# A change to a kernel

A Trainium2 kernel in Tile for eight cores. Each change is traced through the code before it is run; then its result is given, and at the end why.

## The inputs

From the reference program:

~~~python
kernel_name = 'mk_adaln_ffn_d2_seqx_r8_296993'
~~~

The reference program's inputs, by name, type and shape, before any split over the cores:

~~~text
x: bfloat16 [32, 32, 512]
cond_128: bfloat16 [32, 128]
fside_S_0: bfloat16 [32]
L0_cond_weight: bfloat16 [32, 8, 9]
L0_cond_c_weight: bfloat16 [32, 128]
L0_ffn_w_gate: bfloat16 [8, 170, 64]
L0_ffn_w_up: bfloat16 [8, 170, 64]
L0_ffn_w_down: bfloat16 [8, 64, 170]
L1_cond_W0: bfloat16 [128, 128]
L1_cond_b0: bfloat16 [128]
L1_cond_W1: bfloat16 [128, 128]
L1_cond_b1: bfloat16 [128]
L1_cond_W2: bfloat16 [128, 8]
L1_cond_b2: bfloat16 [8]
L1_cond_weight: bfloat16 [8, 32, 32, 1]
L1_cond_bias_k: bfloat16 [8, 32]
L1_ffn_gate_w: bfloat16 [32, 512]
L1_ffn_expert_w: bfloat16 [32, 512, 512]
L1_ffn_expert_b: bfloat16 [32, 512]
~~~

## The kernel

This version passes the check below.

~~~python
import numpy as np
import ml_dtypes
from concourse import bass, mybir
from concourse.kernels.custom_comms.operand import get_peer_info
from concourse.libnrt import PhysicalAddress
F32 = mybir.dt.float32
BF = mybir.dt.bfloat16
U32 = mybir.dt.uint32
I32 = mybir.dt.int32
AF = mybir.ActivationFunctionType
ALU = mybir.AluOpType
AX = mybir.AxisListType
ET = mybir.EngineType
GROUPS = [list(range(8))]
CAP = 32
NW = 8 * 170 * 64
def input_shard_spec():
    ax = ("core_a", "core_b", "hbm")
    pair = ("core_a", "core_b")
    return {
        "x": (ax, None, None),
        "cond_128": (ax, None),
        "L0_ffn_w_gate": (pair, "hbm", None),
        "L0_ffn_w_up": (pair, "hbm", None),
        "L0_ffn_w_down": (pair, None, "hbm"),
    }
def _signs():
    tr = [(1, 2, 3), (1, 4, 5), (1, 7, 6), (2, 4, 6), (2, 5, 7), (3, 4, 7), (3, 6, 5)]
    s = np.zeros((8, 8), np.float32)
    s[0, :] = 1.0
    for i in range(1, 8):
        s[i, i] = 1.0
        s[i, 0] = -1.0
    for a, b, c in tr:
        for p, q, r in ((a, b, c), (b, c, a), (c, a, b)):
            s[q, r] = 1.0
            s[p, r] = -1.0
    return s
S = _signs()
def _variants():
    out = []
    for a in range(4):
        pats, idx = [], []
        for k in range(8):
            p = (S[2 * a, k], S[2 * a + 1, k])
            if p not in pats:
                pats.append(p)
            idx.append(pats.index(p))
        out.append((pats, idx))
    return out
VAR = _variants()
_COLS = {}
def _pack(name, parts):
    at, cols = 0, []
    for n, v in parts.items():
        v = np.asarray(v, np.float32)
        _COLS[n] = (name, at, at + v.shape[1])
        at += v.shape[1]
        cols.append(v)
    return np.concatenate(cols, 1).astype(ml_dtypes.bfloat16)
def _consts():
    p = np.arange(128)
    sg = np.zeros((128, 16))
    for a in range(4):
        for v, (s0, s1) in enumerate(VAR[a][0]):
            sg[:64, a * 4 + v] = s0
            sg[64:, a * 4 + v] = s1
    second = {
        "sgn": sg,
        "pm": np.broadcast_to(np.array([-1.0, 1.0, -1.0, 1.0])[None, :], (128, 4)),
        "m32": p[:, None] // 32 == np.arange(4)[None, :],
        "dI": p[:, None] % 32 == np.arange(32)[None, :],
        "io0": np.broadcast_to(np.arange(0, 32)[None, :], (128, 32)),
        "io1": np.broadcast_to(np.arange(1, 33)[None, :], (128, 32)),
    }
    third = {"krep": np.arange(8)[:, None] == np.arange(256)[None, :] // 32}
    return _pack("c2", second), _pack("c3", third)
def _down_blocks(i, kap):
    j0 = i & 1
    want = [(j0, S[i, 2 * kap]), (1 - j0, S[i, 2 * kap + 1])]
    have = [(0, 1), (1, 1), (0, -1), (1, -1), (0, 1), (1, 1), (0, -1)]
    for f in range(7):
        for l in range(f + 1, 7):
            if have[f] == want[0] and have[l] == want[1]:
                return f, l + 1, l - f
    raise AssertionError
def kernel(tc, ins, outs):
    nc = tc.nc
    out = outs[0]
    V, A, G, T, SY = nc.vector, nc.scalar, nc.gpsimd, nc.tensor, nc.sync
    c2, c3 = _consts()
    t2 = nc.inline_tensor(c2, name="consts2")
    t3 = nc.inline_tensor(c3, name="consts3")
    tz = nc.inline_tensor(np.zeros((128, 3584), ml_dtypes.bfloat16), name="zeros")
    with tc.sbuf_pool(name="sb", bufs=1) as sb, tc.psum_pool(name="ps", bufs=8) as ps:
        def pt(shape=(128, 512), dt=F32):
            return ps.tile(list(shape), dt, name="pt", tag="pt")
        def ptb():
            return pt((128, 1024), BF)
        def st(shape, dt=BF, name=None):
            return sb.tile(list(shape), dt, name=name)
        C2 = st([128, c2.shape[1]], name="C2")
        C3 = st([8, c3.shape[1]], name="C3")
        tiles = {"c2": C2, "c3": C3}
        K = {n: tiles[w][:, a:b] for n, (w, a, b) in _COLS.items()}
        wgu = st([85, 2, 3, 64], name="wgu")
        wd = st([128, 85], name="wd")
        xp = st([128, 520], name="xp")
        wcv = st([8, 32, 9], name="wcv")
        cd = st([4, 128], name="cd")
        ccw = st([32, 128], name="ccw")
        fs = st([1, 32], name="fs")
        W0 = st([128, 128], name="W0")
        W1 = st([128, 128], name="W1")
        W2 = st([128, 8], name="W2")
        b0 = st([1, 128], name="b0")
        b1 = st([1, 128], name="b1")
        b2 = st([1, 8], name="b2")
        wc = st([128, 2, 32], name="wc")
        bk = st([8, 32], name="bk")
        gw = st([32, 512], name="gw")
        eb = st([32, 512], name="eb")
        SY.dma_start(out=wgu[:, 0, 0:2, :], in_=ins["L0_ffn_w_gate"].rearrange("j o d -> o j d"))
        A.dma_start(out=wgu[:, 1, 0:2, :], in_=ins["L0_ffn_w_up"].rearrange("j o d -> o j d"))
        SY.dma_start(out=wd[:], in_=ins["L0_ffn_w_down"].rearrange("j d h -> (j d) h"))
        A.dma_start(out=wcv[:], in_=ins["L0_cond_weight"].rearrange("o c t -> c o t"))
        SY.dma_start(out=cd[:], in_=ins["cond_128"][:, :])
        SY.dma_start(out=ccw[:], in_=ins["L0_cond_c_weight"][:, :])
        SY.dma_start(out=fs[:], in_=ins["fside_S_0"][:].unsqueeze(0))
        SY.dma_start(out=W0[:], in_=ins["L1_cond_W0"][:, :])
        SY.dma_start(out=b0[:], in_=ins["L1_cond_b0"][:].unsqueeze(0))
        SY.dma_start(out=xp[:, 4:516], in_=ins["x"].rearrange("n c l -> (n c) l"))
        SY.dma_start(out=W1[:], in_=ins["L1_cond_W1"][:, :])
        SY.dma_start(out=b1[:], in_=ins["L1_cond_b1"][:].unsqueeze(0))
        SY.dma_start(out=C2[:], in_=t2[:, :])
        SY.dma_start(out=W2[:], in_=ins["L1_cond_W2"][:, :])
        SY.dma_start(out=b2[:], in_=ins["L1_cond_b2"][:].unsqueeze(0))
        SY.dma_start(out=C3[:], in_=t3[:, :])
        SY.dma_start(out=bk[:], in_=ins["L1_cond_bias_k"][:, :])
        SY.dma_start(out=wc[:], in_=ins["L1_cond_weight"].rearrange("(h k) o i u -> (k o) h (i u)", h=2))
        SY.dma_start(out=gw[:], in_=ins["L1_ffn_gate_w"][:, :])
        SY.dma_start(out=eb[:], in_=ins["L1_ffn_expert_b"][:, :])
        D = st([128, 8, 448], name="D")
        SY.dma_start(out=D[85:128].rearrange("p r f -> p (r f)"), in_=tz[0:43, :])
        ew = [st([128, 4, 512], name=f"ew{e}") for e in range(4)]
        pid = SY.partition_id()
        onest = st([128, 128], name="onest")
        G.memset(onest[:], 1.0)
        masks = {}
        def mask(name, rows, src, pattern, op, base, mult):
            if name not in masks:
                masks[name] = st([rows, 128], name=name)
            G.affine_select(
                out=masks[name][:], in_=src, pattern=pattern, compare_op=op, fill=0.0, base=base, channel_multiplier=mult
            )
            K[name] = masks[name][:]
        mask("ident", 128, onest[:], [[1, 128]], ALU.is_equal, 0, -1)
        mask("rep8", 8, onest[0:8, :], [[0, 16], [1, 8]], ALU.is_equal, 0, -1)
        mask("m8", 128, onest[:], [[-8, 16], [0, 8]], ALU.is_ge, 0, 1)
        mask("m8", 128, K["m8"], [[8, 16], [0, 8]], ALU.is_ge, 7, -1)
        mask("tri", 128, onest[:], [[1, 128]], ALU.is_ge, 0, -1)
        with tc.manual_schedule(engines={ET.PE, ET.Activation, ET.DVE}):
            _body(tc, nc, ins, out, locals())
def _body(tc, nc, ins, out, env):
    V, A, G, T, SY = nc.vector, nc.scalar, nc.gpsimd, nc.tensor, nc.sync
    sb, st, pt, ptb, K = env["sb"], env["st"], env["pt"], env["ptb"], env["K"]
    ident, iot0, iot1 = K["ident"], K["io0"], K["io1"]
    wgu, wd, xp, wcv = env["wgu"], env["wd"], env["xp"], env["wcv"]
    cd, ccw, fs, W0, W1, W2 = (env[n] for n in ("cd", "ccw", "fs", "W0", "W1", "W2"))
    b0, b1, b2, wc, bk, gw, eb, ew = (env[n] for n in ("b0", "b1", "b2", "wc", "bk", "gw", "eb", "ew"))
    warm = st([128, 512], name="warm")
    V.memset(warm[:], 0.0)
    halves = st([128, 128], F32, name="halves")
    V.memset(halves[:], 0.5 / NW)
    acc = st([128, 3], F32, name="acc")
    V.memset(acc[:], 0.0)
    ones = env["onest"][:]
    hT, D = st([128, 8, 2, 128], name="hT"), env["D"]
    V.memset(hT[64:128].rearrange("p k q f -> p (k q f)").bitcast(F32), 0.0)
    V.memset(xp[:, 0:4], 0.0)
    V.memset(xp[:, 516:520], 0.0)
    dum = st([128, 2], F32, name="dum")
    A.activation(dum[:, 0:1], halves[:, 0:1], AF.Gelu)
    def busy(n):
        p = pt()
        for _ in range(n):
            T.matmul(p[:], lhsT=warm[:, 0:128], rhs=warm[:], start=True, stop=True)
    busy(8)
    for m in range(2):
        V.tensor_reduce(
            acc[0:85, m : m + 1], wgu[:, m, 0:2, :].rearrange("p j d -> p (j d)"), axis=AX.X, op=ALU.add, apply_absolute_value=True
        )
    V.tensor_reduce(acc[:, 2:3], wd[:], axis=AX.X, op=ALU.add, apply_absolute_value=True)
    accs = st([128, 8, 3], F32, name="accs")
    with tc.collective(replica_groups=GROUPS, shared_outs=[accs[:]], sems=1) as cc:
        inc = cc.remote_dma_broadcast_einops(accs[:], acc[:], remote_sem=cc.sems[0], repeat="R p f -> S p R f")
        cc.wait_inc(cc.sems[0], inc, acquire=[accs[:]])
    A.copy(wgu[:, :, 2, :], wgu[:, :, 0, :])
    p = ptb()
    pv = p[:, 0 : 4 * 86].rearrange("p (g c) -> p g c", c=86)
    for m in range(2):
        for par in range(2):
            T.transpose(
                pv[:, m * 2 + par, 0:85], wgu[:, m, par : par + 2, :].rearrange("p j d -> p (j d)"), ident[0:85, 0:85]
            )
    ur = st([128, 2, 170], name="ur")
    A.copy(ur[:].rearrange("p m (g c) -> p (m g) c", c=85), pv[:, :, 0:85])
    wt = st([128, 9, 128], name="wt")
    wr = st([128, 8, 128], name="wr")
    wv = wcv[:].rearrange("c o t -> c t o")
    def conv_w(t0, n):
        p = pt()
        T.matmul(
            p[:, 0 : n * 128],
            lhsT=K["rep8"][0:8, :],
            rhs=wv[:, t0 : t0 + n, :].unsqueeze(2).to_broadcast([8, n, 4, 32]),
            start=True,
            stop=True,
        )
        return p[:, 0 : n * 128]
    def blocks(eng, t0, n, src):
        eng.tensor_tensor(
            wt[:, t0 : t0 + n, :],
            src,
            K["m8"].unsqueeze(1).to_broadcast([128, n, 128]),
            ALU.mult,
        )
    p = ptb()
    T.transpose(p[:, 0:4], cd[:], ident[0:4, 0:4])
    T.transpose(p[:, 4:36], ccw[:], ident[0:32, 0:32])
    cT = st([128, 36], name="cT")
    A.copy(cT[:], p[:, 0:36])
    cr = st([128, 4, 32], name="cr")
    G.tensor_tensor(
        cr[:],
        cT[:, 0:4].unsqueeze(2).to_broadcast([128, 4, 32]),
        cT[:, 4:36].unsqueeze(1).to_broadcast([128, 4, 32]),
        ALU.mult,
    )
    G.tensor_tensor(cr[0:1], cr[0:1], fs[:].unsqueeze(1).to_broadcast([1, 4, 32]), ALU.add)
    blocks(V, 8, 1, conv_w(8, 1).unsqueeze(1))
    p = pt()
    T.matmul(p[:, 0:24], lhsT=halves[:], rhs=accs[:].rearrange("p r f -> p (r f)"), start=True, stop=True)
    s2 = st([128, 3], F32, name="s2")
    ns2 = st([128, 3], F32, name="ns2")
    sums = p[:, 0:24].rearrange("p (r f) -> p f r", f=3)
    V.tensor_reduce(s2[:], sums, axis=AX.X, op=ALU.add)
    V.tensor_reduce(ns2[:], sums, axis=AX.X, op=ALU.add, negate=True)
    A.copy(wr[:, 0:4, :].rearrange("p t f -> p (t f)"), conv_w(0, 4))
    A.copy(wr[:, 4:8, :].rearrange("p t f -> p (t f)"), conv_w(4, 4))
    hi = st([128, 2, 170], name="hi")
    us = [st([128, 170], name=f"us{m}") for m in range(2)]
    U = st([128, 8, 340], name="U")
    for m in range(2):
        V.tensor_scalar(hi[:, m], ur[:, m], s2[:, m : m + 1], None, ALU.is_gt)
    for m in range(2):
        V.scalar_tensor_tensor(us[m][:], ur[:, m], ns2[:, m : m + 1], hi[:, m], ALU.is_lt, ALU.subtract)
    blocks(V, 0, 4, wr[:, 0:4, :])
    blocks(V, 4, 4, wr[:, 4:8, :])
    with tc.collective(replica_groups=GROUPS, shared_outs=[U[:]], sems=2) as cc:
        incs = [
            cc.remote_dma_broadcast_einops(
                U[:, :, m * 170 : m * 170 + 170], us[m][:], remote_sem=cc.sems[m], repeat="R p f -> S p R f"
            )
            for m in range(2)
        ]
        for m in range(2):
            cc.wait_inc(cc.sems[m], incs[m], acquire=[U[:, :, m * 170 : m * 170 + 170]])
    p = ptb()
    T.transpose(p[0:85, 0:128], wd[:], ident)
    dr = st([85, 128], name="dr")
    A.copy(dr[:], p[0:85, 0:128])
    xs = st([128, 4, 4, 128], name="xs")
    crf = cr[:].rearrange("p n c -> p (n c)")
    pcv = [None] * 4
    def variants(a, v0):
        nv = min(len(VAR[a][0]) - v0, 2)
        V.tensor_tensor(
            xs[:, a, v0 : v0 + nv, :],
            pcv[a][:, 0:128].unsqueeze(1).to_broadcast([128, nv, 128]),
            K["sgn"][:, a * 4 + v0 : a * 4 + v0 + nv].unsqueeze(2).to_broadcast([128, nv, 128]),
            ALU.mult,
        )
    def conv(a):
        p = pcv[a] = pt()
        for t in range(9):
            T.matmul(p[:, 0:128], lhsT=xp[:, a * 128 + t : a * 128 + t + 128], rhs=wt[:, t, :], start=(t == 0), stop=False)
        T.matmul(p[:, 0:128], lhsT=ones, rhs=crf, start=False, stop=True)
        variants(a, 0)
    p = pt()
    T.matmul(p[:, 0:4], lhsT=W0[:], rhs=cT[:, 0:4], start=True, stop=False)
    T.matmul(p[:, 0:4], lhsT=b0[:], rhs=ones[0:1, 0:4], start=False, stop=True)
    h1 = st([128, 4], name="h1")
    A.activation(h1[:], p[:, 0:4], AF.Gelu)
    busy(2)
    p = pt()
    T.matmul(p[:, 0:4], lhsT=W1[:], rhs=h1[:], start=True, stop=False)
    T.matmul(p[:, 0:4], lhsT=b1[:], rhs=ones[0:1, 0:4], start=False, stop=True)
    h2 = st([128, 4], name="h2")
    A.activation(h2[:], p[:, 0:4], AF.Gelu)
    conv(0)
    conv(1)
    p = pt()
    T.matmul(p[0:4, 0:8], lhsT=h2[:], rhs=W2[:], start=True, stop=False)
    T.matmul(p[0:4, 0:8], lhsT=ones[0:1, 0:4], rhs=b2[:], start=False, stop=True)
    sm = st([4, 8], F32, name="sm")
    sv = st([4, 4], F32, name="sv")
    V.tensor_reduce(sv[:, 0:1], p[0:4, 0:8], axis=AX.X, op=ALU.max, negate=True)
    conv(2)
    conv(3)
    A.activation(sm[:], p[0:4, 0:8], AF.Exp, bias=sv[:, 0:1], accum_out=sv[:, 1:2])
    A.activation(dum[:, 1:2], halves[:, 0:1], AF.Silu)
    nsg = st([128, 1], F32, name="nsg")
    fin = st([128, 1], F32, name="fin")
    V.tensor_scalar(nsg[:], s2[:, 0:1], -2.0, None, ALU.mult)
    for a in range(1, 4):
        variants(a, 2)
    hd = st([85, 128], name="hd")
    td = st([85, 128], name="td")
    ds = st([85, 512], name="ds")
    V.tensor_scalar(hd[:], dr[:], s2[0:85, 2:3], None, ALU.is_gt)
    V.scalar_tensor_tensor(td[:], dr[:], ns2[0:85, 2:3], hd[:], ALU.is_lt, ALU.subtract)
    G.tensor_tensor(
        ds[:].rearrange("p (v f) -> p v f", v=4),
        td[:].unsqueeze(1).to_broadcast([85, 4, 128]),
        K["pm"][0:85, :].unsqueeze(2).to_broadcast([85, 4, 128]),
        ALU.mult,
    )
    V.scalar_tensor_tensor(fin[:], s2[:, 1:2], -4.0, s2[:, 2:3], ALU.mult, ALU.mult)
    with tc.collective(replica_groups=GROUPS, shared_outs=[D[0:85]], sems=1) as cc:
        inc = cc.remote_dma_broadcast_einops(D[0:85], ds[:, 0:448], remote_sem=cc.sems[0], repeat="R p f -> S p R f")
        cc.wait_inc(cc.sems[0], inc, acquire=[D[0:85]])
    SY, pid = nc.sync, env["pid"]
    for e in range(4):
        G.tensor_copy(ew[e][0:1, 0, 0:1], D[0:1, 0, 0:1])
        SY.dma_start(
            out=ew[e][:],
            in_=ins["L1_ffn_expert_w"][bass.ds(pid * 4 + e, 1), :, :].rearrange("e (c p) d -> p (e c) d", p=128),
        )
    V.reciprocal(sv[:, 2:3], sv[:, 1:2])
    att = st([4, 8], name="att")
    V.tensor_scalar(att[:], sm[:], sv[:, 2:3], None, ALU.mult)
    h = st([128, 8, 2, 85], name="h")
    U5 = U[:].rearrange("p (b h) (m q o) -> p b h q m o", h=2, m=2, q=2)
    def gate_up(k):
        p = pt()
        for a in range(4):
            m = (2 * a) ^ k
            T.matmul(
                p[:, 0:340],
                lhsT=xs[:, a, VAR[a][1][k], :],
                rhs=U5[:, m // 2, :, m % 2],
                start=(a == 0),
                stop=(a == 3),
            )
        p4 = p[:, 0:340].rearrange("p (h m o) -> p h m o", h=2, m=2)
        sl = sb.tile([128, 2, 85], F32, name="sl", tag="sl", bufs=3)
        A.activation(sl[:], p4[:, :, 0, :], AF.Silu, scale=nsg[:, 0:1])
        V.tensor_tensor(h[:, k], p4[:, :, 1, :], sl[:], ALU.mult)
    def h_t(k):
        p = ptb()
        for q in range(2):
            T.transpose(p[0:85, q * 128 : (q + 1) * 128], h[:, k, q, :], ident)
        dst = hT[0:85, k, :, :].rearrange("p q f -> p (q f)")
        if k % 2 == 0:
            A.copy(dst, p[0:85, 0:256])
        else:
            V.tensor_copy(dst, p[0:85, 0:256])
    gate_up(0)
    gate_up(1)
    p = ptb()
    T.transpose(p[0:8, 0:4], att[:], ident[0:4, 0:4])
    attT = st([8, 4], name="attT")
    V.tensor_copy(attT[:], p[0:8, 0:4])
    gate_up(2)
    h_t(0)
    R = st([8, 4, 32], name="R")
    V.tensor_tensor(
        R[:],
        attT[:].unsqueeze(2).to_broadcast([8, 4, 32]),
        bk[:].unsqueeze(1).to_broadcast([8, 4, 32]),
        ALU.mult,
    )
    Rm = R[:].rearrange("p n o -> p (n o)")
    p = pt()
    for hf in range(2):
        T.matmul(p[:, hf * 4 : hf * 4 + 4], lhsT=K["krep"][:, hf * 128 : hf * 128 + 128], rhs=attT[:], start=True, stop=True)
    gate_up(3)
    E = st([128, 8, 32], name="E")
    V.tensor_tensor(
        E[:],
        p[:, 0:8].unsqueeze(2).to_broadcast([128, 8, 32]),
        K["dI"].unsqueeze(1).to_broadcast([128, 8, 32]),
        ALU.mult,
    )
    h_t(1)
    gate_up(4)
    h_t(2)
    pagg = pt()
    for hf in range(2):
        T.matmul(
            pagg[:, 0:32],
            lhsT=E[:, hf * 4 : hf * 4 + 4, :].rearrange("p n o -> p (n o)"),
            rhs=wc[:, hf, :],
            start=(hf == 0),
            stop=(hf == 1),
        )
    gate_up(5)
    BT = st([128, 4, 32], name="BT")
    V.tensor_tensor(
        BT[:],
        pagg[:, 0:32].unsqueeze(1).to_broadcast([128, 4, 32]),
        K["m32"].unsqueeze(2).to_broadcast([128, 4, 32]),
        ALU.mult,
    )
    h_t(3)
    gate_up(6)
    h_t(4)
    gT = st([128, 4, 32], name="gT")
    p = ptb()
    for c in range(4):
        T.transpose(p[:, c * 32 : c * 32 + 32], gw[:, c * 128 : (c + 1) * 128], ident[0:32, 0:32])
    T.transpose(p[:, 128:256], BT[:].rearrange("p n i -> p (n i)"), ident)
    pab = pt()
    T.matmul(pab[:, 0:1], lhsT=Rm, rhs=ones[0:8, 0:1], start=True, stop=True)
    gate_up(7)
    B = st([128, 128], name="B")
    V.tensor_copy(gT[:].rearrange("p c e -> p (c e)"), p[:, 0:128])
    V.tensor_copy(B[:], p[:, 128:256])
    Bm = B[:]
    ab = st([128, 1], F32, name="ab")
    V.tensor_copy(ab[:], pab[:, 0:1])
    h_t(5)
    every = [st([128, 7, 256], name=f"every{i}") for i in range(2)]
    for i in range(2):
        A.dma_start(out=every[i][:].rearrange("p r f -> p (r f)"), in_=env["tz"][:, 0:1792])
    D4 = D[:].rearrange("p (b h) (v f) -> p b h v f", h=2, v=7)
    accd = [pt() for _ in range(4)]
    def down(kap, i):
        f, l, stp = _down_blocks(i, kap)
        for q in range(2):
            T.matmul(
                accd[kap][:, 0:128],
                lhsT=hT[:, i, q, :],
                rhs=D4[:, (i >> 1) ^ kap, q, f:l:stp, :],
                start=(i == 0 and q == 0),
                stop=(i == 7 and q == 1),
            )
    for i in range(4):
        down(0, i)
    h_t(6)
    for i in range(4):
        down(1, i)
    for i in range(4, 6):
        down(0, i)
    h_t(7)
    for i in range(4, 6):
        down(1, i)
    down(0, 6)
    down(1, 6)
    down(0, 7)
    down(1, 7)
    x1 = st([128, 512], F32, name="x1")
    y1 = st([128, 512], F32, name="y1")
    x1b = st([128, 512], name="x1b")
    x2T = st([128, 4, 128], name="x2T")
    x2 = st([128, 512], name="x2")
    pms = [pt() for _ in range(3)]
    p2 = pt()
    for b, n in enumerate((256, 128, 128)):
        T.matmul(pms[b][:, 0:n], lhsT=ones[0:8, :], rhs=Rm.unsqueeze(1).to_broadcast([8, n // 128, 128]), start=True, stop=True)
    def resid(c):
        cs = slice(c * 128, c * 128 + 128)
        V.scalar_tensor_tensor(x1b[:, cs], accd[c][:, 0:128], fin[:, 0:1], xp[:, 4 + c * 128 : 132 + c * 128], ALU.mult, ALU.add)
    def mix(c):
        cs = slice(c * 128, c * 128 + 128)
        b, o = (0, c * 128) if c < 2 else (c - 1, 0)
        T.matmul(pms[b][:, o : o + 128], lhsT=x1b[:, cs], rhs=Bm, start=False, stop=True, skip_group_check=True)
        if c == 1:
            A.copy(x2T[:, 0:2].rearrange("p c f -> p (c f)"), pms[0][:, 0:256])
        elif c > 1:
            A.copy(x2T[:, c], pms[b][:, 0:128])
    def rest(c):
        cs = slice(c * 128, c * 128 + 128)
        A.activation(y1[:, cs], accd[c][:, 0:128], AF.Copy, scale=fin[:, 0:1])
        G.tensor_tensor(x1[:, cs], y1[:, cs], xp[:, 4 + c * 128 : 132 + c * 128], ALU.add)
    resid(0)
    resid(1)
    for i in range(8):
        down(2, i)
    mix(0)
    mix(1)
    rest(0)
    rest(1)
    resid(2)
    for i in range(8):
        down(3, i)
    mix(2)
    resid(3)
    rest(2)
    WT = [st([128, 4, 512], name=f"WT{e}") for e in range(4)]
    def expert_t(e, c2, p=None, cs=(0, 1)):
        p = ptb() if p is None else p
        for c in cs:
            for oc in range(4):
                T.transpose(
                    p[:, c * 512 + oc * 128 : c * 512 + oc * 128 + 128],
                    ew[e][:, oc, (c2 * 2 + c) * 128 : (c2 * 2 + c + 1) * 128],
                    ident,
                )
        return e, c2, p
    def expert_c(held, eng):
        e, c2, p = held
        dst = WT[e][:, c2 * 2 : c2 * 2 + 2, :].rearrange("p c f -> p (c f)")
        if eng is A:
            A.copy(dst, p[:])
        else:
            eng.tensor_copy(dst, p[:])
    T.matmul(p2[:, 0:384], lhsT=Bm, rhs=x1b[:, 0:384], start=True, stop=True)
    p0 = ptb()
    expert_t(0, 0, p0, (0,))
    mix(3)
    pl = pt()
    for c in range(4):
        if c == 3:
            held = expert_t(0, 0, p0, (1,))
        T.matmul(pl[:, 0:32], lhsT=x2T[:, c, :], rhs=gT[:, c, :], start=(c == 0), stop=(c == 3))
    T.matmul(p2[:, 384:512], lhsT=Bm, rhs=x1b[:, 384:512], start=True, stop=True, skip_group_check=True)
    expert_c(held, A)
    A.activation(x2[:], p2[:], AF.Identity, bias=ab[:, 0:1])
    expert_c(expert_t(0, 1), A)
    rest(3)
    mx = st([128, 8], F32, name="mx")
    mi = st([128, 8], U32, name="mi")
    V.max(mx[:], pl[:, 0:32])
    V.max_index(mi[:], mx[:], pl[:, 0:32])
    oe = st([128, 2, 32], name="oe")
    V.tensor_tensor(
        oe[:],
        iot0.unsqueeze(1).to_broadcast([128, 2, 32]),
        mi[:, 0:2].unsqueeze(2).to_broadcast([128, 2, 32]),
        ALU.is_equal,
    )
    p0 = ptb()
    expert_t(1, 0, p0, (0,))
    pp = pt()
    T.matmul(pp[:, 0:32], lhsT=K["tri"], rhs=oe[:, 0, :], start=True, stop=False)
    T.matmul(pp[:, 0:32], lhsT=K["tri"], rhs=oe[:, 1, :], start=False, stop=True)
    held = [expert_t(1, 0, p0, (1,)), expert_t(1, 1)]
    p0 = ptb()
    expert_t(2, 0, p0, (0,))
    msk = st([128, 32], name="msk")
    V.tensor_tensor(msk[:], oe[:, 0, :], oe[:, 1, :], ALU.add)
    pos = st([128, 32], name="pos")
    V.tensor_tensor(pos[:], pp[:, 0:32], msk[:], ALU.mult)
    P = st([128, 2, 8, 2, CAP], name="P")
    posv = pos[:].rearrange("p (s h e) -> p h s e", h=2, e=2)
    def slots(eng, hf):
        eng.tensor_tensor(
            P[:, hf],
            iot1.unsqueeze(1).unsqueeze(1).to_broadcast([128, 8, 2, CAP]),
            posv[:, hf].unsqueeze(3).to_broadcast([128, 8, 2, CAP]),
            ALU.is_equal,
        )
    kmx = st([128, 8], F32, name="kmx")
    slots(V, 0)
    G.tensor_tensor(
        P[:, 1],
        iot1.unsqueeze(1).unsqueeze(1).to_broadcast([128, 8, 2, CAP]),
        posv[:, 1].unsqueeze(3).to_broadcast([128, 8, 2, CAP]),
        ALU.subtract,
    )
    V.max(kmx[:], pp[:, 0:32])
    expert_c(held[0], V)
    XS = [st([128, 8, 4, 64], name=f"XS{i}") for i in range(2)]
    XG = [st([128, 8, 256], name=f"XG{i}") for i in range(2)]
    pg = [pt() for _ in range(4)]
    def gather_part(hf, c, q, s0, s1, eng):
        T.matmul(
            q,
            lhsT=x2[:, c * 128 : (c + 1) * 128],
            rhs=P[:, hf, s0:s1].rearrange("p s e q -> p (s e q)"),
            start=True,
            stop=True,
        )
        src = q.rearrange("p (s f) -> p s f", f=64)
        if eng is V:
            V.tensor_copy(XS[hf][:, s0:s1, c, :], src)
        else:
            A.copy(XS[hf][:, s0:s1, c, :], src)
    def gather(hf, c, eng):
        gather_part(hf, c, pg[c][:], 0, 8, eng)
    def send(hf):
        with tc.collective(replica_groups=GROUPS, shared_outs=[XG[hf][:]], sems=1) as cc:
            inc = cc.remote_dma_broadcast_einops(
                XG[hf][:], XS[hf][:].rearrange("p s c f -> p s (c f)"), remote_sem=cc.sems[0], rearrange="R P S F -> S P R F"
            )
            cc.wait_inc(cc.sems[0], inc, acquire=[XG[hf][:]])
    gather(0, 0, A)
    gather(0, 1, V)
    gather(0, 2, A)
    gather_part(0, 3, pg[3][:, 0:256], 0, 4, A)
    gather_part(0, 3, pp[:, 256:512], 4, 8, V)
    send(0)
    V.tensor_scalar(P[:, 1], P[:, 1], 0.0, None, ALU.is_equal)
    expert_c(held[1], V)
    expert_c(expert_t(2, 0, p0, (1,)), A)
    expert_c(expert_t(2, 1), V)
    spare = pt(), ptb()
    over = int(np.float32(CAP + 1).view(np.int32))
    flag = nc.values_load(kmx[127:128, 0:1].bitcast(I32), engines={ET.PE, ET.Activation, ET.DVE, ET.SP})
    with tc.If(flag >= over):
        _overflow(tc, nc, ins, env, spare, x1, x2T, oe, mx, msk, pos)
    gather(1, 0, A)
    gather(1, 1, V)
    gather(1, 2, A)
    gather(1, 3, A)
    send(1)
    held = [expert_t(3, 0), expert_t(3, 1)]
    XR = st([128, 2, 4, 4, 8, 16], name="XR")
    def relay(hf, c):
        V.tensor_copy(XR[:, hf, c], XG[hf][:, :, c * 64 : c * 64 + 64].rearrange("p r (g s) -> p g r s", s=16))
    def ffn(pf, hf, g, c, c0, n):
        T.matmul(
            pf[:, 0:n],
            lhsT=XR[:, hf, c, g].rearrange("p r s -> p (r s)"),
            rhs=WT[hf * 2 + g // 2][:, c, c0 : c0 + n],
            start=(c == 0),
            stop=(c == 3),
        )
    YA = st([128, 4, 512], name="YA")
    parts = ((0, 256), (256, 128), (384, 128))
    YB = [st([128, 4, n], name=f"YB{i}") for i, (_, n) in enumerate(parts)]
    Z = st([128, 8, 512], name="Z")
    PT = st([128, 8, 128], name="PT")
    cwT = st([32, 128], name="cwT")
    pa = [pt() for _ in range(4)]
    for c in range(4):
        relay(0, c)
        for g in range(4):
            ffn(pa[g], 0, g, c, 0, 512)
    cwt = _weights(nc, st, oe, mx, "")
    Pw = st([128, 8, 2, 2, CAP], name="Pw")
    cwv = cwt[:].rearrange("p (s h e) -> p h s e", h=2, e=2)
    for hf in range(2):
        G.tensor_tensor(Pw[:, :, hf], P[:, hf], cwv[:, hf].unsqueeze(3).to_broadcast([128, 8, 2, CAP]), ALU.mult)
    expert_c(held[0], A)
    expert_c(held[1], V)
    for c in range(4):
        relay(1, c)
    for g in range(4):
        if g % 2 == 1:
            A.copy(YA[:, g, :], pa[g][:])
        else:
            V.tensor_copy(YA[:, g, :], pa[g][:])
    for i, (c0, n) in enumerate(parts):
        if i == 2:
            p = ptb()
            for c in range(8):
                T.transpose(p[:, c * 128 : (c + 1) * 128], Pw[:, c].rearrange("p h e q -> p (h e q)"), ident)
            A.copy(PT[:, 0:4].rearrange("p c f -> p (c f)"), p[:, 0:512])
            V.tensor_copy(PT[:, 4:8].rearrange("p c f -> p (c f)"), p[:, 512:1024])
            p = ptb()
            T.transpose(p[0:32, 0:128], cwt[:], ident)
            V.tensor_copy(cwT[:], p[0:32, 0:128])
        for g in range(4):
            p = pt()
            for c in range(4):
                ffn(p, 1, g, c, c0, n)
            if g % 2 == 0:
                A.copy(YB[i][:, g, :], p[:, 0:n])
            else:
                V.tensor_copy(YB[i][:, g, :], p[:, 0:n])
    ret = "R (S s) g f -> S (g s) R f"
    zs = [Z[0:64]] + [Z[64:128, :, c0 : c0 + n] for c0, n in parts]
    with tc.collective(replica_groups=GROUPS, shared_outs=[Z[:]], sems=4) as cc:
        incs = [
            cc.remote_dma_broadcast_einops(z, y[:], remote_sem=cc.sems[i], rearrange=ret)
            for i, (z, y) in enumerate(zip(zs, [YA] + YB))
        ]
        for i, z in enumerate(zs):
            cc.wait_inc(cc.sems[i], incs[i], acquire=[z])
    pc = [pt() for _ in parts]
    res = [st([128, 256], name=f"res{i}") for i in range(2)]
    for q, (c0, n) in zip(pc[:2], parts):
        T.matmul(q[:, 0:n], lhsT=cwT[:], rhs=eb[:, c0 : c0 + n], start=True, stop=False)
    for i, (c0, n) in enumerate(parts):
        o = c0 % 256
        q = pc[i][:, 0:n]
        if i == 2:
            T.matmul(q, lhsT=cwT[:], rhs=eb[:, c0 : c0 + n], start=True, stop=False)
        for c in range(8):
            T.matmul(q, lhsT=PT[:, c, :], rhs=Z[:, c, c0 : c0 + n], start=False, stop=(c == 7))
        V.tensor_tensor(res[c0 // 256][:, o : o + n], q, x1[:, c0 : c0 + n], ALU.add)
    with tc.collective(
        replica_groups=GROUPS, shared_outs=[every[0][:], every[1][:]], sems=2, alternate_barrier_sems=True
    ) as cc:
        for arm in tc.SwitchCoreId([ET.Pool], n=512):
            chip = _chip(arm)
            if arm.logical % 8:
                peer = get_peer_info(arm.pa, chip[0])
                for i in range(2):
                    cc.remote_dma(
                        every[i][:, arm.logical % 8 - 1, :],
                        res[i][:],
                        remote_sem=cc.sems[i],
                        pid=peer.peer_pid,
                        routing_id=peer.peer_routing_id,
                        dma_engine_mask=peer.peer_dma_mask,
                    )
            else:
                total = sum(get_peer_info(pa, chip[0]).peer_dma_mask.bit_count() for pa in chip[1:])
                cc.wait_entry_barrier(synchronizes=[every[0][:], every[1][:]])
                for i in range(2):
                    cc.wait_inc(cc.sems[i], total, acquire=[every[i][:]])
    ov = out.rearrange("(r n) c l -> (n c) r l", r=8)
    for i in range(2):
        hs = slice(i * 256, i * 256 + 256)
        A.dma_start(out=ov[:, 0, hs], in_=res[i][:])
        SY.dma_start(out=ov[:, 1:8, hs], in_=every[i][:])
def _chip(arm):
    mine = [PhysicalAddress(arm.pa.node_id, arm.pa.rid, pnc) for pnc in range(8)]
    mine.sort(key=lambda pa: pa.to_logical())
    assert [pa.to_logical() for pa in mine] == [arm.logical - arm.logical % 8 + r for r in range(8)]
    return mine
def _weights(nc, st, oe, mx, name):
    V, A = nc.vector, nc.scalar
    df = st([128, 4], F32, name="df" + name)
    cwt = st([128, 32], name="cwt" + name)
    tw = st([128, 32], name="tw" + name)
    V.tensor_tensor(df[:, 0:1], mx[:, 0:1], mx[:, 1:2], ALU.subtract)
    A.activation(df[:, 1:2], df[:, 0:1], AF.Tanh, scale=0.5)
    V.tensor_scalar(df[:, 2:3], df[:, 1:2], 0.5, 0.5, ALU.mult, ALU.add)
    V.tensor_scalar(df[:, 3:4], df[:, 1:2], -0.5, 0.5, ALU.mult, ALU.add)
    V.tensor_scalar(tw[:], oe[:, 0, :], df[:, 2:3], None, ALU.mult)
    V.scalar_tensor_tensor(cwt[:], oe[:, 1, :], df[:, 3:4], tw[:], ALU.mult, ALU.add)
    return cwt
def _overflow(tc, nc, ins, env, spare, x1, x2T, oe, mx, msk, pos):
    V, A, T, SY = nc.vector, nc.scalar, nc.tensor, nc.sync
    sb, st, pt, ptb, K = env["sb"], env["st"], env["pt"], env["ptb"], env["K"]
    pf, pb = spare
    T.matmul(pf[:, 0:32], lhsT=env["onest"][:], rhs=msk[:], start=True, stop=True)
    key = st([128, 32], F32, name="key")
    V.scalar_tensor_tensor(key[:], pf[:, 0:32], 32.0, K["io0"], ALU.mult, ALU.add)
    kmx = st([128, 8], F32, name="kmxo")
    kix = st([128, 8], U32, name="kix")
    V.max(kmx[:], key[:])
    V.max_index(kix[:], kmx[:], key[:])
    cwt = _weights(nc, st, oe, mx, "o")
    left = st([128, 32], F32, name="left")
    V.scalar_tensor_tensor(left[:], pos[:], float(CAP) + 0.5, cwt[:], ALU.is_gt, ALU.mult)
    kif = st([128, 8], F32, name="kif")
    V.tensor_copy(kif[:], kix[:])
    sel = st([128, 32], F32, name="sel")
    wj = st([128, 1], F32, name="wj")
    we = st([128, 4, 512], name="we")
    weT = st([128, 4, 512], name="weT")
    key_over = int(np.float32(32 * (CAP + 1)).view(np.int32))
    def expert(j):
        e = nc.values_load(kix[0:1, j : j + 1], engines={ET.SP}, min_val=0, max_val=31)
        SY.dma_start(
            out=we[:], in_=ins["L1_ffn_expert_w"][bass.ds(e, 1), :, :].rearrange("e (c p) d -> p (e c) d", p=128)
        )
        V.tensor_scalar(sel[:], K["io0"], kif[:, j : j + 1], None, ALU.is_equal)
        V.tensor_tensor(sel[:], sel[:], left[:], ALU.mult)
        V.tensor_reduce(wj[:], sel[:], axis=AX.X, op=ALU.add)
        for c2 in range(2):
            for c in range(2):
                for oc in range(4):
                    o = c * 512 + oc * 128
                    T.transpose(pb[:, o : o + 128], we[:, oc, (c2 * 2 + c) * 128 : (c2 * 2 + c + 1) * 128], K["ident"])
            A.copy(weT[:, c2 * 2 : c2 * 2 + 2, :].rearrange("p c f -> p (c f)"), pb[:])
        for c in range(4):
            T.matmul(pf[:], lhsT=x2T[:, c, :], rhs=weT[:, c, :], start=(c == 0), stop=(c == 3))
        V.scalar_tensor_tensor(x1[:], pf[:], wj[:, 0:1], x1[:], ALU.mult, ALU.add)
    def chain(j):
        expert(j)
        if j + 1 < 256 // (CAP + 1):
            more = nc.values_load(kmx[0:1, j + 1 : j + 2].bitcast(I32), engines={ET.PE, ET.Activation, ET.DVE, ET.SP})
            with tc.If(more >= key_over):
                chain(j + 1)
    chain(0)
~~~

## The check

Each version is built for the chip and then run in the instruction-level simulator with its race detector on. The run must end, and the outputs must be finite and agree with the reference within bounds. A version can fail by a data race, a semaphore race, a deadlock, NaN or inf, wrong values, a read of memory that it has not written, or a refusal by the build. The simulator fills memory that was never written with NaN and refuses most reads of bytes that still belong to an earlier tile. Tile gives a tile its slot at its first write; tiles of one tag take their slots in the order in which the code first writes them, while other ready work may be reordered; a deadlock over slots is found when the kernel is built.

## Change 1, to the kernel above

~~~diff
--- before.py
+++ after.py
@@ -225,6 +225,8 @@
             K["m8"].unsqueeze(1).to_broadcast([128, n, 128]),
             ALU.mult,
         )
+    psum = pt()
+    T.matmul(psum[:, 0:24], lhsT=halves[:], rhs=accs[:].rearrange("p r f -> p (r f)"), start=True, stop=True)
     p = ptb()
     T.transpose(p[:, 0:4], cd[:], ident[0:4, 0:4])
     T.transpose(p[:, 4:36], ccw[:], ident[0:32, 0:32])
@@ -238,16 +240,14 @@
         ALU.mult,
     )
     G.tensor_tensor(cr[0:1], cr[0:1], fs[:].unsqueeze(1).to_broadcast([1, 4, 32]), ALU.add)
-    blocks(V, 8, 1, conv_w(8, 1).unsqueeze(1))
-    p = pt()
-    T.matmul(p[:, 0:24], lhsT=halves[:], rhs=accs[:].rearrange("p r f -> p (r f)"), start=True, stop=True)
+    w8 = conv_w(8, 1)
     s2 = st([128, 3], F32, name="s2")
     ns2 = st([128, 3], F32, name="ns2")
-    sums = p[:, 0:24].rearrange("p (r f) -> p f r", f=3)
+    sums = psum[:, 0:24].rearrange("p (r f) -> p f r", f=3)
     V.tensor_reduce(s2[:], sums, axis=AX.X, op=ALU.add)
     V.tensor_reduce(ns2[:], sums, axis=AX.X, op=ALU.add, negate=True)
     A.copy(wr[:, 0:4, :].rearrange("p t f -> p (t f)"), conv_w(0, 4))
-    A.copy(wr[:, 4:8, :].rearrange("p t f -> p (t f)"), conv_w(4, 4))
+    w4 = conv_w(4, 4)
     hi = st([128, 2, 170], name="hi")
     us = [st([128, 170], name=f"us{m}") for m in range(2)]
     U = st([128, 8, 340], name="U")
@@ -257,6 +257,7 @@
         V.scalar_tensor_tensor(us[m][:], ur[:, m], ns2[:, m : m + 1], hi[:, m], ALU.is_lt, ALU.subtract)
     blocks(V, 0, 4, wr[:, 0:4, :])
     blocks(V, 4, 4, wr[:, 4:8, :])
+    blocks(V, 8, 1, w8.unsqueeze(1))
     with tc.collective(replica_groups=GROUPS, shared_outs=[U[:]], sems=2) as cc:
         incs = [
             cc.remote_dma_broadcast_einops(
@@ -266,10 +267,8 @@
         ]
         for m in range(2):
             cc.wait_inc(cc.sems[m], incs[m], acquire=[U[:, :, m * 170 : m * 170 + 170]])
-    p = ptb()
-    T.transpose(p[0:85, 0:128], wd[:], ident)
-    dr = st([85, 128], name="dr")
-    A.copy(dr[:], p[0:85, 0:128])
+    pdr = ptb()
+    T.transpose(pdr[0:85, 0:128], wd[:], ident)
     xs = st([128, 4, 4, 128], name="xs")
     crf = cr[:].rearrange("p n c -> p (n c)")
     pcv = [None] * 4
@@ -292,24 +291,28 @@
     T.matmul(p[:, 0:4], lhsT=b0[:], rhs=ones[0:1, 0:4], start=False, stop=True)
     h1 = st([128, 4], name="h1")
     A.activation(h1[:], p[:, 0:4], AF.Gelu)
-    busy(2)
+    A.copy(wr[:, 4:8, :].rearrange("p t f -> p (t f)"), w4)
+    busy(1)
     p = pt()
     T.matmul(p[:, 0:4], lhsT=W1[:], rhs=h1[:], start=True, stop=False)
     T.matmul(p[:, 0:4], lhsT=b1[:], rhs=ones[0:1, 0:4], start=False, stop=True)
     h2 = st([128, 4], name="h2")
     A.activation(h2[:], p[:, 0:4], AF.Gelu)
-    conv(0)
-    conv(1)
+    A.activation(dum[:, 1:2], halves[:, 0:1], AF.Silu)
+    dr = st([85, 128], name="dr")
+    A.copy(dr[:], pdr[0:85, 0:128])
+    for a in range(4):
+        conv(a)
     p = pt()
     T.matmul(p[0:4, 0:8], lhsT=h2[:], rhs=W2[:], start=True, stop=False)
     T.matmul(p[0:4, 0:8], lhsT=ones[0:1, 0:4], rhs=b2[:], start=False, stop=True)
+    sv = st([4, 4], F32, name="sv")
+    zt = st([4, 8], F32, name="zt")
+    rz = st([4, 8], F32, name="rz")
     sm = st([4, 8], F32, name="sm")
-    sv = st([4, 4], F32, name="sv")
     V.tensor_reduce(sv[:, 0:1], p[0:4, 0:8], axis=AX.X, op=ALU.max, negate=True)
-    conv(2)
-    conv(3)
-    A.activation(sm[:], p[0:4, 0:8], AF.Exp, bias=sv[:, 0:1], accum_out=sv[:, 1:2])
-    A.activation(dum[:, 1:2], halves[:, 0:1], AF.Silu)
+    V.tensor_scalar(zt[:], p[0:4, 0:8], sv[:, 0:1], None, ALU.add)
+    A.activation(zt[:], zt[:], AF.Tanh, scale=0.5)
     nsg = st([128, 1], F32, name="nsg")
     fin = st([128, 1], F32, name="fin")
     V.tensor_scalar(nsg[:], s2[:, 0:1], -2.0, None, ALU.mult)
@@ -337,6 +340,10 @@
             out=ew[e][:],
             in_=ins["L1_ffn_expert_w"][bass.ds(pid * 4 + e, 1), :, :].rearrange("e (c p) d -> p (e c) d", p=128),
         )
+    V.tensor_scalar(rz[:], zt[:], -1.0, 1.0, ALU.mult, ALU.add)
+    V.reciprocal(rz[:], rz[:])
+    V.scalar_tensor_tensor(sm[:], zt[:], 1.0, rz[:], ALU.add, ALU.mult)
+    V.tensor_reduce(sv[:, 1:2], sm[:], axis=AX.X, op=ALU.add)
     V.reciprocal(sv[:, 2:3], sv[:, 1:2])
     att = st([4, 8], name="att")
     V.tensor_scalar(att[:], sm[:], sv[:, 2:3], None, ALU.mult)
~~~

### Trace

1. The diff, hunk by hunk.
   - Hunk 1 adds `psum = pt()` and its `halves` by `accs` matmul, ahead of the `cT` transposes. It touches one slot of tag `pt`.
   - Hunk 2 removes the old sums matmul and the early `blocks(V, 8, 1, ...)`. It adds `w8 = conv_w(8, 1)`, reads the sums from `psum`, and replaces the copy into `wr[:, 4:8, :]` with `w4 = conv_w(4, 4)`.
   - Hunk 3 places `blocks(V, 8, 1, w8.unsqueeze(1))` after the other two `blocks` calls.
   - Hunk 4 renames the `wd` transpose target to `pdr` and removes `dr` and its copy from that place.
   - Hunk 5 puts `A.copy(wr[:, 4:8, :]..., w4)` after the `h1` Gelu, changes `busy(2)` to `busy(1)`, moves the Silu dummy and the `dr` copy after the `h2` Gelu, and runs the four `conv(a)` together. It adds `zt` and `rz`, [4, 8] F32, and a Tanh in place of Exp.
   - Hunk 6 computes `sm` from `zt` and `rz`, and its row sum.

2. Hunk 1: `accs` is acquired by the first collective's `cc.wait_inc(...)`, which stands earlier in the code. `halves` is set by `V.memset(halves[:], 0.5 / NW)`. Both operands are F32, and the output is 24 fp32 columns in one bank with `start=True, stop=True`. The group is single and legal. The readers of `psum` are the two `V.tensor_reduce` lines, each with one PSUM input. This closes on those lines.

3. PSUM slots, tag `pt`, bufs=8, in the order of first writes: 1 `busy(8)`; 2 gate/up transposes; 3 `psum`; 4 `cT`; 5 `w8`; 6 `conv_w(0, 4)`; 7 `w4`; 8 `pdr`; 9 `W0`; 10 `busy(1)`; 11 `W1`; 12 to 15 `conv(0..3)`; 16 `W2`.
   - Does a tile wait on a release that itself needs later PE work? Tile 9 can take the slot of 1, which only PE uses. Tile 10 takes that of 2, freed by the `ur` copy. Tile 11 can at the latest take that of 3, freed by the two reduces.
   - Tile 12 can at the latest take the slot of 4, freed by `A.copy(cT...)`. Tile 13 can at the latest take that of 5, freed by `blocks(V, 8, 1, ...)`. Tile 14 can at the latest take that of 6, freed by the copy into `wr[:, 0:4]`.
   - Tile 15 can at the latest take that of 7, freed by the `w4` copy, which follows the `h1` Gelu on ScalarE. That Gelu needs only tile 9. Tile 16 can at the latest take that of 8, freed by the `dr` copy after the `h2` Gelu, which needs tile 11.
   - Every release depends on PE work that stands before the tile wanting the slot. No cycle is found.

4. Hunks 2 and 3: who writes what `blocks` reads? `blocks` computes `wt[:, t0 : t0 + n, :]` from `src` times `K["m8"]`.
   - For `t0=0`, `src` is `wr[:, 0:4, :]`, written by the surviving `A.copy(wr[:, 0:4, :]..., conv_w(0, 4))` above it.
   - For `t0=8`, `src` is `w8`, written by the matmul in `conv_w(8, 1)` above it: 128 columns, one PSUM input. Good.
   - For `t0=4`, the line is unchanged: `blocks(V, 4, 4, wr[:, 4:8, :])`. It stands before the `U` collective. The line that wrote `wr[:, 4:8, :]` above it has been replaced by `w4 = conv_w(4, 4)`, which writes PSUM only.

5. Is there another writer of `wr[:, 4:8, :]` before that `blocks` call? `wr` is made by `st([128, 8, 128], name="wr")` and has no memset. Its writers are the copy into indices 0 to 3 and, in hunk 5, `A.copy(wr[:, 4:8, :]..., w4)` after `A.activation(h1[:], ...)`. The second comes after the `U` collective, the `wd` transpose and the `W0` matmuls, so it is later in the code than the read.

6. Could the dependency tracking turn the order round, so that the read waits for the copy? Dependencies are tracked from the access history as instructions are traced. The `V.tensor_tensor` reading indices 4 to 7 is traced first, so the later copy is a write after a read: the copy waits for the read. VectorE is also under `tc.manual_schedule`, so its instruction stays at its place. The read therefore comes before the only write, on every schedule.

7. What are those bytes? `wr` is a bf16 tile of 8 * 128 * 2 = 2048 bytes per partition; the first copy fills bytes 0 to 1023. Bytes 1024 to 2047 have not been written when VectorE reads them. The pool has `bufs=1` and `wr` its own name, so no other tile is printed as sharing that slot. The memory is never written and holds NaN. Multiplying by the 0/1 mask does not clean it: NaN times 0 is NaN, so `wt[:, 4:8, :]` would be NaN, and `conv(a)` for t=4 to 7 would carry it into `xs`.

8. Does the write-after-read wait create a deadlock before this matters? The copy of `w4` on ScalarE waits for `blocks(V, 4, 4, ...)`, which waits for nothing after it: VectorE's earlier lines need `ur`, `s2`, `ns2`, and `wr[:, 0:4]`, all produced by earlier ScalarE, VectorE and PE work. There is no hang, so the read runs.

9. Hunk 4: `dr` is now written after `h2`, and its first readers, `V.tensor_scalar(hd[:], dr[:], ...)` and the `td` line, stand after the conv calls. `pdr` is bf16, and ScalarE may read PSUM in any dtype. Closed. `xs` is read only from `gate_up`, later still.

10. Hunk 5, softmax: `sv[:, 0:1]` holds minus the maximum, so `zt = z - max`, at most 0. `p[0:4, 0:8]` is the one PSUM tensor input, and the scalar is an SBUF pointer at the same start partition. Tanh with scale 0.5 gives t in (-1, 0].

11. Hunk 6: `rz` becomes 1 - t in [1, 2), inverted by `V.reciprocal`, and `sm = (t + 1) * rz`. Since (1 + t) / (1 - t) with t = tanh(z/2) equals exp(z), the numbers are right, and the maximal entry gives 1, so the sum is at least 1. `sv[:, 1:2]` is written by the new reduce before `V.reciprocal(sv[:, 2:3], sv[:, 1:2])`. The removed `accum_out` is thus replaced. The new tiles are 32 bytes per partition each. Closed.

12. The Silu dummy writes `dum[:, 1:2]` from `halves`, set long before. `busy(1)` only shortens a filler. Neither changes a value.

13. Weighing: the softmax rewrite and the slot order hold. One fault is certain: `blocks(V, 4, 4, wr[:, 4:8, :])` is traced ahead of `A.copy(wr[:, 4:8, :]..., w4)`, the only writer of those bytes. The first event is the read of memory never written; NaN on the way is its consequence, so the category of the read ranks first and NaN second. The forecast is a failure on that read.

Verdict before the run: it reads memory that it has not written, or goes out of bounds (chance of passing: 2 in 100).

### Result

The version read memory that it had not written, or went out of bounds.

~~~text
concourse.bass_interp.WorkerFailure: Worker process crashed during simulation: 1 (exit code 1), 2 (exit code 1), 3 (exit code 1), 4 (exit code 1), 5 (exit code 1), 6 (exit code 1), 7 (exit code 1), 8 (exit code 1)
Worker 1 raised RuntimeError: Attempt to read data for sbuf tensor wr_199 (id: 43) accessed memory that's uninitialized
(The other workers' errors are in this exception's `raised`, and on stderr.)
~~~

## Trying a fix

Steps 4 to 7 found it: the message's `wr_199` is `wr`, read uninitialized by `blocks(V, 4, 4, wr[:, 4:8, :])`. That block must follow its copy and precede `conv(0)`. Moving the block, not the copy, keeps the `h1` Gelu first on ScalarE.

~~~diff
--- before.py
+++ after.py
@@ -257,5 +257,4 @@
         V.scalar_tensor_tensor(us[m][:], ur[:, m], ns2[:, m : m + 1], hi[:, m], ALU.is_lt, ALU.subtract)
     blocks(V, 0, 4, wr[:, 0:4, :])
-    blocks(V, 4, 4, wr[:, 4:8, :])
     blocks(V, 8, 1, w8.unsqueeze(1))
     with tc.collective(replica_groups=GROUPS, shared_outs=[U[:]], sems=2) as cc:
@@ -293,4 +292,5 @@
     A.activation(h1[:], p[:, 0:4], AF.Gelu)
     A.copy(wr[:, 4:8, :].rearrange("p t f -> p (t f)"), w4)
+    blocks(V, 4, 4, wr[:, 4:8, :])
     busy(1)
     p = pt()
~~~

The VectorE read of `wr[:, 4:8, :]` now waits for the copy, and `conv(0)` waits for the block. The copy needs only `w4` and the earlier `h1` Gelu, so no wait cycle arises, and no tile is added. A second fault could still show in the softmax rewrite or over the PSUM slots, but both hold when recounted, so a pass is likely. Chance of passing: 91 in 100.

The patched version passed the check.

The patched version passed, which confirms the cure: the `t0=4` block reads after its copy, and the late copy behind the `h1` Gelu is kept. It gives up only that block's place above the `U` collective. Moving the copy above the block would also supply the bytes but undo that deferral. No run tested the softmax or slot hunks alone, and the patched version was not run on a chip.

## Why change 1 failed

Dependencies follow the traced order, by the code and the message: a copy traced after a read becomes a write after that read and cannot supply its value. Before the change, the copy of `conv_w(4, 4)` stood above the `blocks` calls that read `wr`, so the read waited for it. A chip would be harmed too: by the code, VectorE would multiply leftover SBUF bytes into `wt[:, 4:8, :]`, weights for taps 4 to 7. That is not run.

The trace in hindsight. Steps 4 to 7 decided it, and they hold. Step 8's "There is no hang, so the read runs" is borne out by the message, which reports the read. The patched version keeps the Tanh softmax and the slot order of step 3, so its pass bears out steps 10 and 11 within the check's bounds and shows no slot deadlock; it tests neither alone.

To carry over. When a copy into a staging buffer is moved down past other code, find every reader that touches any of those indices and needs the copied values, and check that each still stands below the copy in traced order; Tile turns a later write into a write after a read and does not reorder it ahead.
